# A change to a kernel

A Trainium2 kernel in raw Bass. Each change is traced through the code before it is run; then its result is given, and at the end why.

## The inputs

The reference program's inputs, by name, type and shape:

~~~text
L0_attn_x: float32 [8, 256, 128]
L0_attn_Wq: float32 [512, 128]
L0_attn_Wk: float32 [512, 128]
L0_attn_Wv: float32 [1024, 128]
L0_attn_Wg: float32 [1024, 128]
L0_attn_Wo: float32 [128, 1024]
L0_attn_gn_weight: float32 [1024]
L0_attn_gn_bias: float32 [1024]
L0_ffn_ln1_g: float32 [128]
L0_ffn_ln1_b: float32 [128]
L0_ffn_w_qkv: float32 [128, 384]
L0_ffn_b_qkv: float32 [384]
L0_ffn_w_o: float32 [128, 128]
L0_ffn_b_o: float32 [128]
L0_ffn_ln2_g: float32 [128]
L0_ffn_ln2_b: float32 [128]
L0_ffn_gate_w: float32 [128, 8]
L0_ffn_gate_b: float32 [8]
L0_ffn_W1: float32 [8, 128, 512]
L0_ffn_b1: float32 [8, 512]
L0_ffn_W2: float32 [8, 512, 128]
L0_ffn_b2: float32 [8, 128]
~~~

## The kernel

This version passes the check below. Parts that the changes do not touch are left out, as marked.

~~~python
from contextlib import ExitStack
import numpy as np
import concourse.bass as bass
from concourse import mybir
F32 = mybir.dt.float32
F32R = mybir.dt.float32r
U32 = mybir.dt.uint32
ALU = mybir.AluOpType
ACT = mybir.ActivationFunctionType
AX = mybir.AxisListType
P = 128
SEQ = 256
D = 128
CT = 4
CH = CT * P
CB = CH // SEQ
EPS = 1e-5
HA, DK = 16, 8
# ... lines 19 to 24 stand in the diff
        self.sem, self.per = sem, per
    def __call__(self, n, k):
        return n * self.per + k
def constants(NT):
    inv = (1.0 / np.float32(10000.0) ** (np.arange(0, DR, 2, dtype=np.float32) / np.float32(DR))).astype(np.float32)
    fr = np.arange(SEQ, dtype=np.float32)[:, None] * inv[None, :]
    emb = np.concatenate([fr, fr], -1)
    cos = np.tile(np.cos(emb).T, (2, 1)).astype(np.float32)
    sin = np.tile(np.sin(emb).T * np.where(np.arange(DR) < DR // 2, -1.0, 1.0)[:, None], (2, 1)).astype(np.float32)
    gamma = 1.0 - np.exp2(-5.0 - np.arange(HR, dtype=np.float64))
    s = np.arange(P)[:, None]
    dec = np.zeros((P, HR, 3 * P))
    for h in range(HR):
        rel = np.arange(P)[None, :] - s
        diag = np.where(rel >= 0, gamma[h] ** np.maximum(rel, 0), 0.0)
        dec[:, h, 0:P] = diag
# ... lines 41 to 53 stand in the diff
def laid_out(w):
    def strips(v):
        v = v.reshape(-1, GA, 4, 1, DK)
        return np.concatenate([v, v, v, np.zeros_like(v)], 3).reshape(-1, GA * P)
# ... lines 58 to 60 left out
    bqk = np.stack([strips(bias[k * D:(k + 1) * D]).reshape(GA, P).T for k in range(2)], 1)
# ... lines 62 to 76 left out
def build(nc, a, out):
    x_d = a["L0_attn_x"]
    NTOK = x_d.shape[0] * x_d.shape[1]
    NT = NTOK // P
    NCH = NTOK // CH
    ctx = ExitStack()
    scope = [ctx]
    with ctx:
        def sb(name, shape, dt=F32):
            return scope[0].enter_context(nc.sbuf_tensor(name, shape, dt))
        def sg(name, per):
            return Signal(ctx.enter_context(nc.semaphore(name)), per)
# ... lines 89 to 94 left out
        wkp = sb("wkp", [P, GA, 4, 4, DK])
        wo = sb("wo", [P, D])
        gate_w = sb("gate_w", [P, E])
        b2 = sb("b2", [E, D])
        bqk = sb("bqk", [P, 2, GA])
        bql = sb("bql", [P, 2, GA])
        bv_bc = sb("bv_bc", [P, D])
        bo_bc = sb("bo_bc", [P, D])
# ... lines 103 to 118 stand in the diff
        mv = sb("mv", [P, CT, 2])
        r1 = sb("r1", [P, CT])
        r12 = sb("r12", [P, CT])
        z = sb("z", [P, CT, D])
# ... lines 123 to 125 left out
        h2l = sb("h2l", [P, CH], F32R)
        hid = sb("hid", [P, 2, FT, CH])
        tmp = sb("tmp", [P, 2, CH])
        ew = sb("ew", [P, CT, E])
        xn = sb("xn", [P, CT, D])
        hT = sb("hT", [P, CH])
        tqk = sb("tqk", [P, 2, CH])
        hi = sb("hi", [P, 2, CH], F32R)
# ... lines 134 to 141 stand in the diff
        x1 = sb("x1", [P, CT, D])
        st2 = sb("st2", [P, CT, 6])
        mv2 = sb("mv2", [P, CT, 2])
        r2 = sb("r2", [P, CT])
# ... lines 146 to 152 left out
        ev = sb("ev", [P, CT])
        den = sb("den", [P, CT])
        gw1 = sb("gw1", [P, CT])
        gw2 = sb("gw2", [P, CT])
# ... lines 157 to 162 stand in the diff
        sc = sb("sc", [P, 2, 3 * P])
        ost = sb("ost", [P, 2, 2, 6])
        omv = sb("omv", [P, 2, 2, 2])
        ors = sb("ors", [P, 2, 3, 2])
        oh = sb("oh", [P, 2, 2, P])
        on = sb("on", [P, 2, SEQ])
        sg1 = sb("sg1", [P, HR, SEQ])
        zT = sb("zT", [P, SEQ])
        th = sb("th", [P, 2, 2 * SEQ])
        qkr = [sb("qr", [P, 2, 4, SEQ]), sb("kr", [P, 2, 4, SEQ])]
# ... lines 173 to 186 stand in the diff
            stat=8, rstd=1, z=4, chain_z=1).items()}
        r.update({k: sg("r_" + k, v) for k, v in dict(
            zTp=1, zT=1, qkp=4, qk=4, swap_q=64, swap_k=64, swap_sin=4, cos=4, rot=4, vp=4, vr=4, gp=4, th=4, sgT=4, scp=8, sc=8, op=8, ost=16, omv=16,
            chain=8, ors=8, shift=8, oh=16, ohTp=8, on=8, yT=8, wop=1, x_done=1).items()})
        swapped = r["swap_q"], r["swap_k"]
        stored = ctx.enter_context(nc.semaphore("stored"))
        passed = ctx.enter_context(nc.semaphore("passed"))
        x_flat = x_sb[:].rearrange("p n d -> p (n d)")
# ... lines 195 to 201 stand in the diff
            if rnd == 0:
                eng.pre(e, n0, 0)
            eng.turn(e, n0 - 1, -1, False, True, False)
            eng.steps(e, n0, 0, False, True)
            eng.turn(e, n0, 0, True, True, False)
            with e.Fori(1, NCH - 1) as c:
                eng.steps(e, c + n0, c, True, True)
                eng.turn(e, c + n0, c, True, True, True)
            last = n0 + NCH - 1
# ... lines 211 to 220 left out
        START, FILL = 2, 3
# ... lines 222 to 224 left out
            def fill(many):
                nonlocal piece
                for _ in range(many if on else 0):
                    do(piece)
                    piece += 1
# ... lines 230 to 269 left out
        class SpRet:
            @staticmethod
            def piece(e, s, c, bb, p, base=6):
                if p in (2, 4):
                    b = p // 2 - 1
                    e.wait_ge(r["qk"].sem, r["qk"](s, p))
                    for i in range(4):
                        lo, other = i * DR // 2, (i ^ 1) * DR // 2
                        e.dma_start(swap[lo:lo + DR // 2, b, :, :], qkr[b][other:other + DR // 2, bb, :, :]).then_inc(swapped[b].sem, 16)
# ... lines 279 to 284 left out
        def _(e):
            e.dma_start(x_sb[:, 0:CT, :], x_tok[:, 0:CT, :]).then_inc(ld["x0"], 16)
            for dst, src in (
                (ident[:], a["c_ident"]), (vec[:], a["vec"]), (wv[:], a["wv"]), (bqk[:], a["bqk"]), (bql[:], a["bql"]),
                (wqp[:].rearrange("p g j a k -> p (g j a k)"), a["wqp"]), (wkp[:].rearrange("p g j a k -> p (g j a k)"), a["wkp"]),
                (bv_bc[:], a["L0_ffn_b_qkv"][2 * D:3 * D].partition_broadcast(P)), (mask[:], a["c_mask"]),
            ):
# ... lines 292 to 298 stand in the diff
                e.dma_start(dst, src).then_inc(ld["late"], 16)
            e.dma_start(w1_in, a["w1"].rearrange("p x f -> p (x f)")).then_inc(ld["moe"], 16)
# ... lines 301 to 309 stand in the diff
                e.wait_ge(f["x_done"].sem, f["x_done"](c + NCH, 1))
                e.dma_start(out_tok[:, bass.ds(c * CT, CT), :], x_sb[:, bass.ds(c * CT, CT), :]).then_inc(stored, 16)
            e.wait_ge(stored, 16 * NCH)
        class PoolFfn:
            @staticmethod
            def pre(e, n, c):
                e.wait_ge(f["stat"].sem, f["stat"](n, 8))
                e.sem_inc(passed)
                e.tensor_scalar(ln_t[:, 0, :], mv[:, :, 1], 1.0, EPS, ALU.mult, ALU.add).then_inc(f["chain"].sem, 1)
                e.wait_ge(f["chain"].sem, f["chain"](n, 1))
                e.sem_inc(passed)
                e.tensor_tensor(r1[:], ln_t[:, 0, :], mhalf[:], ALU.pow).then_inc(f["chain"].sem, 1)
                e.wait_ge(f["chain"].sem, f["chain"](n, 2))
                e.sem_inc(passed)
                e.tensor_tensor(ln_t[:, 1, :], r1[:], r1[:], ALU.mult).then_inc(f["chain"].sem, 1)
                e.wait_ge(f["chain"].sem, f["chain"](n, 3))
                e.sem_inc(passed)
                e.tensor_tensor(ln_t[:, 2, :], ln_t[:, 1, :], mv[:, :, 1], ALU.mult).then_inc(f["chain"].sem, 1)
                e.wait_ge(f["chain"].sem, f["chain"](n, 4))
                e.sem_inc(passed)
                e.tensor_scalar(ln_t[:, 3, :], ln_t[:, 2, :], 1.0, EPS, ALU.mult, ALU.add).then_inc(f["chain"].sem, 1)
                e.wait_ge(f["chain"].sem, f["chain"](n, 5))
                e.sem_inc(passed)
                e.tensor_tensor(ln_t[:, 4, :], ln_t[:, 3, :], mhalf[:], ALU.pow).then_inc(f["chain"].sem, 1)
                e.wait_ge(f["chain"].sem, f["chain"](n, 6))
                e.sem_inc(passed)
                e.tensor_tensor(r12[:], r1[:], ln_t[:, 4, :], ALU.mult).then_inc(f["rstd"].sem, 1)
# ... lines 337 to 342 stand in the diff
                    e.sem_inc(passed)
                    e.tensor_scalar(ln_t[:, 5, :], mv2[:, :, 1], 1.0, EPS, ALU.mult, ALU.add).then_inc(f["chain2"].sem, 1)
                    e.wait_ge(f["chain2"].sem, f["chain2"](n, 1))
                    e.sem_inc(passed)
# ... lines 347 to 349 left out
            def piece(e, n, c, piece):
# ... lines 351 to 354 left out
                before = f["acc"] if x else f["acc0"]
                e.wait_ge(before.sem, before(n, x or 1))
                e.sem_inc(passed)
                xc = x_flat[:, bass.ds(c * CH, CH)]
                e.tensor_tensor(xc, xc, tmp[:, x % 2, :], ALU.add).then_inc((f["acc"] if x < E - 1 else f["x_done"]).sem, 1)
# ... lines 360 to 376 stand in the diff
                    PoolFfn.piece(e, n, c, piece)
        class PoolRet:
            @staticmethod
            def norm(e, c):
                e.wait_ge(r["stat"].sem, r["stat"](c, 8))
                e.sem_inc(passed)
                e.tensor_scalar(ln_t[:, 0, :], mv[:, :, 1], 1.0, EPS, ALU.mult, ALU.add).then_inc(r["chain_z"].sem, 1)
                e.wait_ge(r["chain_z"].sem, r["chain_z"](c, 1))
                e.sem_inc(passed)
                e.tensor_tensor(r1[:], ln_t[:, 0, :], mhalf[:], ALU.pow).then_inc(r["rstd"].sem, 1)
            @staticmethod
            def piece(e, s, c, bb, p, base=6):
                if p in SIN:
# ... lines 390 to 392 left out
                    e.tensor_tensor(part, part, cos[:].unsqueeze(1).broadcast_to([P, 2, SEQ]), ALU.mult).then_inc(r["cos"].sem, 1)
            @staticmethod
            def steps(e, c, steps, before, after):
                def group_rstd(u):
# ... lines 397 to 400 left out
                    e.tensor_scalar(ors[:, b, 0, :], omv[:, b, :, 1], 1.0, EPS, ALU.mult, ALU.add).then_inc(r["chain"].sem, 1)
                    e.wait_ge(r["chain"].sem, r["chain"](2 * c, u + 1))
                    e.sem_inc(passed)
                    e.tensor_tensor(ors[:, b, 1, :], ors[:, b, 0, :], mhalf[:, 0:2], ALU.pow).then_inc(r["ors"].sem, 1)
                def gate(u):
                    h, bb = u % HR, u // HR % 2
                    e.wait_ge(r["on"].sem, r["on"](2 * c, u + 1))
                    if h == 0:
                        e.wait_ge(r["sgT"].sem, r["sgT"](2 * c, 4 * (u // HR) + 4))
                    e.tensor_tensor(yT[:, bb, h, :], on[:, u % 2, :], sgT[bb][:, h, :], ALU.mult).then_inc(r["yT"].sem, 1)
                for u in steps:
                    if on_way(u - 4, before):
                        gate(u - 4)
                    planned(e, PoolRet, c, u, 0, before, after)
                    if on_way(u - 1, before):
                        group_rstd(u - 1)
                    planned(e, PoolRet, c, u, 1, before, after)
                    if u == 3 and after:
                        PoolRet.norm(e, c + 1)
                    if u == 3 and not after:
                        PoolFfn.pre(e, NCH, 0)
# ... lines 422 to 431 stand in the diff
                e.bn_stats(s_[:, t, :], src(t)).then_inc(sig.sem, 1)
            for t in range(CT):
                e.wait_ge(sig.sem, sig(n, t + 1))
                e.sem_inc(passed)
                e.bn_aggr(m_[:, t, :], s_[:, t, :]).then_inc(sig.sem, 1)
        class DveFfn:
# ... lines 438 to 441 left out
            def rows(e, n, c):
                e.wait_ge(f["stat"].sem, f["stat"](n, 8))
                e.wait_ge(f["rstd"].sem, f["rstd"](n, 1))
                for t in range(CT):
                    e.tensor_scalar(z[:, t, :], x_flat[:, bass.ds((c * CT + t) * D, D)], mv[:, t, 0:1], r12[:, t:t + 1],
                                    ALU.subtract, ALU.mult).then_inc(f["z"].sem, 1)
            @staticmethod
            def pre(e, n, c):
                DveFfn.stats(e, n, c)
                DveFfn.rows(e, n, c)
            @staticmethod
            def pack(e, n, i):
                e.wait_ge(f["hi"].sem, f["hi"](n, i + 1))
                e.wait_ge(f["tqk"].sem, f["tqk"](n, i + 1))
                e.scalar_tensor_tensor((kp if i % 2 else qp)[:, i // 2, :], hi[:, i % 2, :], mask[:, 1, i % 2:i % 2 + 1], tqk[:, i % 2, :],
                                       ALU.mult, ALU.add).then_inc(f["pack"].sem, 1)
# ... lines 458 to 470 stand in the diff
                                rec[:, s % 2, :, :].unsqueeze(3).broadcast_to([P, 2, 4, DK]), ALU.mult).then_inc(f["o_tm"].sem, 1)
            @staticmethod
            def biggest(e, n, s, pr, moe):
                e.wait_ge(f["s_ps"].sem, f["s_ps"](n, 2 * s + pr + 1))
                e.tensor_reduce(msp[:, s % 2, :, 64 * pr + AUG:64 * pr + AUG + 33:32].rearrange("p q j -> p j q"),
                                ps[:, score_banks(2 * s + pr, moe), :].rearrange("p j (q k) -> p j q k", q=2), AX.X, ALU.max, negate=True).then_inc(f["smax"].sem, 1)
            @staticmethod
            def piece(e, n, piece, alone=False):
# ... lines 479 to 482 left out
                if x == 0:
                    e.wait_ge(f["ew"].sem, f["ew"](n, 1))
                if x:
                    e.wait_ge(f["acc"].sem, f["acc"](n, max(x - 1, 1)))
                e.tensor_tensor(tmp[:, x % 2, :].rearrange("p (t d) -> p t d", d=D), ps[:, out_bank(x, alone), :].rearrange("p (t d) -> p t d", d=D),
                                ew[:, :, x:x + 1].broadcast_to([P, CT, D]), ALU.mult).then_inc(f["tmp"].sem, 1)
            @staticmethod
            def steps(e, n, c, moe, ahead):
                fill = filler(0, moe, lambda piece: DveFfn.piece(e, n - 1, piece))
                if not moe:
                    e.wait_ge(ld["x"], 16)
# ... lines 494 to 498 left out
                if not moe:
                    DveFfn.pack(e, n, 5)
                fill(START)
                for s in range(8):
                    bb, g = divmod(s, GA)
                    e.wait_ge(f["mTp"].sem, f["mTp"](n, s + 1))
                    e.tensor_tensor(qm[:, s % 2, :], ps[:, 5, 0:SEQ], qp[:, g, bb * SEQ:(bb + 1) * SEQ].bitcast(F32), ALU.add).then_inc(f["qm"].sem, 1)
                    if s < 7:
# ... lines 507 to 512 stand in the diff
                        DveFfn.pack(e, n, 6)
                        DveFfn.pack(e, n, 7)
                    if s == 0:
                        DveFfn.residual(e, n, c)
                    if ahead and s == 4:
                        DveFfn.stats(e, n + 1, c + 1)
                    if ahead and s == 6:
                        DveFfn.rows(e, n + 1, c + 1)
                    if not ahead and n < NCH:
                        if s == 4:
                            DveRet.stats(e, 0)
# ... lines 524 to 529 stand in the diff
                    if not moe and n == 0:
                        e.wait_ge(w1_high.sem, s + 1)
                        e.tensor_tensor(w1l[:, s, :], w1_in[:, s * FT * P:(s + 1) * FT * P], w1h[:, s, :].bitcast(F32), ALU.subtract).then_inc(w1_low.sem, 1)
            @staticmethod
            def turn(e, n, c, tail, head, moe):
                fill = filler(REST, moe, lambda piece: DveFfn.piece(e, n - 1, piece))
                def pack(*groups):
                    for i in groups if head else ():
# ... lines 538 to 547 stand in the diff
                    DveFfn.value_rows(e, n + 1, 2)
                if tail:
                    e.wait_ge(f["x1p"].sem, f["x1p"](n, 1))
                    e.wait_ge(f["xnb"].sem, f["xnb"](n, 1))
                    e.tensor_tensor(x1c, ps[:, 4, :], xn[:].rearrange("p t d -> p (t d)"), ALU.add).then_inc(f["x1"].sem, 1)
                    e.wait_ge(f["x1"].sem, f["x1"](n, 1))
                    norm_stats(e, n, lambda t: x1[:, t, :], st2, mv2, f["stat2"])
                pack(0, 1)
                fill(2)
                if tail:
                    e.wait_ge(f["stat2"].sem, f["stat2"](n, 8))
                    e.wait_ge(f["rstd2"].sem, f["rstd2"](n, 1))
                    for t in range(CT):
                        e.tensor_scalar(o_tm[:, t, :], x1[:, t, :], mv2[:, t, 0:1], r2[:, t:t + 1], ALU.subtract, ALU.mult).then_inc(f["z2"].sem, 1)
# ... lines 562 to 576 left out
                    e.tensor_tensor(h2l[:], h2n[:], h2h[:].bitcast(F32), ALU.subtract).then_inc(f["h2l"].sem, 1)
# ... lines 578 to 585 left out
                    e.wait_ge(f["ewn"].sem, f["ewn"](n, 1))
# ... lines 587 to 590 left out
                    e.tensor_copy(ew[:], ewn[:]).then_inc(f["ew"].sem, 1)
# ... lines 592 to 594 left out
                    e.tensor_scalar(xn[:, t, :], x_flat[:, bass.ds((c * CT + t) * D, D)], mv[:, t, 0:1], r1[:, t:t + 1], ALU.subtract, ALU.mult).then_inc(f["xn"].sem, 1)
# ... lines 596 to 624 left out
                e.tensor_tensor(ewn[:], ew_a[:], ew_b[:], ALU.add).then_inc(f["ewn"].sem, 1)
# ... lines 626 to 629 left out
        class DveRet:
# ... lines 631 to 636 left out
            def rows(e, c):
                e.wait_ge(r["stat"].sem, r["stat"](c, 8))
                e.wait_ge(r["rstd"].sem, r["rstd"](c, 1))
# ... lines 640 to 643 left out
            def piece(e, s, c, bb, p, base=6):
                bank = ps[:, base + p % 2, :]
# ... lines 646 to 656 left out
                    e.wait_ge(r["cos"].sem, r["cos"](s, 2 * b + i + 1))
                    e.tensor_tensor(part, part, swap[:, b, 2 * i:2 * i + 2, :], ALU.add).then_inc(r["rot"].sem, 1)
                if p in SILU:
                    i = SILU.index(p)
                    bank = ps[:, base + (9 + i) % 2, :]
# ... lines 662 to 664 left out
                if p == OUT[1]:
                    e.wait_ge(r["wop"].sem, r["wop"](s, 1))
                    xs = x_flat[:, bass.ds(s * (SEQ // P * D), SEQ // P * D)]
                    e.scalar_tensor_tensor(xs, ps[:, 5, 0:SEQ // P * D], 0.5, xs, ALU.mult, ALU.add).then_inc(r["x_done"].sem, 1)
            @staticmethod
            def steps(e, c, steps, before, after):
                def decayed(u):
                    e.wait_ge(r["scp"].sem, r["scp"](2 * c, u + 1))
                    wait_earlier(e, r["op"], 2 * c, u - 1)
                    e.tensor_tensor(sc[:, u % 2, :], ps[:, u % 2, 0:3 * P], decay[:, u % HR, :], ALU.mult).then_inc(r["sc"].sem, 1)
                def group_stats(u):
# ... lines 676 to 680 left out
                    for q in range(2):
                        e.wait_ge(r["ost"].sem, r["ost"](2 * c, 2 * u + q + 1))
                        e.sem_inc(passed)
                        e.bn_aggr(omv[:, b, q, :], ost[:, b, q, :]).then_inc(r["omv"].sem, 1)
                def group_shift(u):
# ... lines 686 to 691 stand in the diff
                    planned(e, DveRet, c, u, 0, before, after)
                    if on_way(u - 2, before):
                        group_shift(u - 2)
                    if on_way(u - 1, before):
                        group_stats(u - 1)
                    planned(e, DveRet, c, u, 1, before, after)
# ... lines 698 to 707 left out
        def _(e):
            e.wait_ge(ld["x0"], 16)
            run(e, DveFfn, DveRet)
        class ActFfn:
            @staticmethod
            def pre(e, n, c):
                pass
            @staticmethod
            def evac_out(e, n, s):
# ... lines 717 to 723 stand in the diff
                if x == E:
                    return
                e.wait_ge(f["zps"].sem, f["zps"](n, piece + 1))
                if k == 0 and x >= 2:
# ... lines 728 to 730 left out
            def steps(e, n, c, moe, ahead):
                fill = filler(0, moe, lambda piece: ActFfn.hidden(e, n - 1, piece))
                def grown(u):
                    e.wait_ge(f["st_ps"].sem, f["st_ps"](n, u + 1))
                    if u >= 2:
                        e.wait_ge(f["pv"].sem, f["pv"](n, u - 1))
                    e.activation(pt[:, u % 2, :, :], ps[:, 2:4, :], ACT.Exp, scale=float(DK) ** -0.5).then_inc(f["pexp"].sem, 1)
                fill(START)
# ... lines 739 to 753 stand in the diff
                def query_key(*groups):
                    for i in groups if head else ():
                        e.wait_ge(f["qkp"].sem, f["qkp"](n + 1, i + 1))
                        if i >= 2:
                            e.wait_ge(f["pack"].sem, f["pack"](n + 1, i - 1))
                        e.activation(hi[:, i % 2, :], ps[:, i % 4, :], ACT.Identity, bias=bqk[:, i % 2, i // 2:i // 2 + 1]).then_inc(f["hi"].sem, 1)
# ... lines 760 to 774 stand in the diff
                    e.wait_ge(f["h2Tp"].sem, f["h2Tp"](n, 1))
                    e.activation(h2n[:], ps[:, 5, :], ACT.Identity, scale=vec[:, G2:G2 + 1], bias=vec[:, L2B:L2B + 1]).then_inc(f["h2n"].sem, 1)
                query_key(4)
                fill(1)
                if tail:
# ... lines 780 to 782 left out
                if tail:
                    e.wait_ge(f["h2n"].sem, f["h2n"](n, 1))
                    e.activation(h2h[:], h2n[:], ACT.Identity).then_inc(f["h2h"].sem, 1)
                query_key(5, 6, 7)
                if tail:
                    e.wait_ge(f["ewTp"].sem, f["ewTp"](n, 1))
                    e.activation(ewT[:], ps[0:E, 5, :], ACT.Identity).then_inc(f["ewT"].sem, 1)
# ... lines 790 to 793 left out
        class ActRet:
            @staticmethod
            def piece(e, s, c, bb, p, base=6):
                bank = ps[:, base + p % 2, :]
                if p == 0:
                    e.wait_ge(r["zTp"].sem, r["zTp"](s, 1))
                    e.activation(zT[:], ps[:, 5, 0:SEQ], ACT.Identity).then_inc(r["zT"].sem, 1)
                if 1 <= p <= 4:
                    b, i = divmod(p - 1, 2)
                    e.wait_ge(r["qkp"].sem, r["qkp"](s, p))
# ... lines 804 to 809 stand in the diff
                    i = p - 9
                    e.wait_ge(r["gp"].sem, r["gp"](s, i + 1))
                    wait_earlier(e, r["sgT"], s, i - 1)
                    e.activation(th[:, i % 2, :], bank, ACT.Tanh, scale=0.5).then_inc(r["th"].sem, 1)
            @staticmethod
            def steps(e, c, steps, before, after):
# ... lines 816 to 838 left out
        def transposes(e, dst, src, sig):
            for t in range(CT):
                last = e.transpose(dst(t), src(t), ident[:])
            last.then_inc(sig.sem, 1)
        class PeFfn:
            @staticmethod
            def pre(e, n, c):
                pass
# ... lines 847 to 849 left out
                    e.wait_ge(f["tqk"].sem, f["tqk"](n, i - 3))
                wp = (wkp if i % 2 else wqp)[:, i // 2, :, :, :].rearrange("p j a k -> p (j a k)")
                e.matmul(ps[:, i % 4, :], wp, hT[:], start=True, stop=True).then_inc(f["qkp"].sem, 1)
            @staticmethod
            def value_rows(e, n, bank):
                for t in range(CT):
                    last = e.matmul(ps[:, bank, t * D:(t + 1) * D], hT[:, t * P:(t + 1) * P], wv[:], start=True, stop=True)
                last.then_inc(f["vps"].sem, 1)
            @staticmethod
            def scores(e, n, s, pr, moe):
                bb, g = divmod(s, GA)
# ... lines 861 to 863 left out
                    e.wait_ge(f["pack"].sem, f["pack"](n, 8))
                elif s < GA and pr == 0 and not moe:
                    e.wait_ge(f["pack"].sem, f["pack"](n, 2 * s + 2))
                if u == 2 and not moe:
                    e.wait_ge(f["tqk"].sem, f["tqk"](n, 6))
                if u:
                    e.wait_ge(f["smax"].sem, f["smax"](n, u if moe or u == 1 else u - 1))
                bank = ps[:, score_banks(u, moe), :]
                for q in range(2):
                    for jj in range(2):
                        j = 32 * (2 * pr + jj)
                        last = e.matmul(bank[:, jj, q * SEQ:(q + 1) * SEQ], qp[j:j + 32, g, lo + q * P:lo + (q + 1) * P],
                                        kp[j:j + 32, g, lo:lo + SEQ], start=True, stop=True)
                last.then_inc(f["s_ps"].sem, 1)
            @staticmethod
            def scores_t(e, n, s, pr):
                bb, g = divmod(s, GA)
                lo = bb * SEQ
                u = 2 * s + pr
                if u:
                    e.wait_ge(f["pexp"].sem, f["pexp"](n, u))
                else:
                    e.wait_ge(f["tqk"].sem, f["tqk"](n, 8))
                if pr == 0:
                    e.wait_ge(f["qm"].sem, f["qm"](n, s + 1))
                for q in range(2):
                    for jj in range(2):
                        j = 32 * (2 * pr + jj)
                        last = e.matmul(ps[:, 2 + jj, q * SEQ:(q + 1) * SEQ], kp[j:j + 32, g, lo + q * P:lo + (q + 1) * P],
                                        qm[j:j + 32, s % 2, :], start=True, stop=True)
                last.then_inc(f["st_ps"].sem, 1)
            @staticmethod
            def values(e, n, s, pr):
# ... lines 897 to 911 stand in the diff
                e.wait_ge(f["ou"].sem, f["ou"](n, s + 1))
# ... lines 913 to 919 stand in the diff
                x, k = divmod(piece, 4)
                if x < E:
                    if piece == 0:
                        e.wait_ge(f["h2l"].sem, f["h2l"](n, 1))
# ... lines 924 to 927 left out
                    parts = ((w1h, h2h), (w1l, h2h), (w1h, h2l))
                    for i, (w, h) in enumerate(parts):
                        last = e.matmul(ps[:, hidden_bank(piece, alone), :], w[:, x, k * P:(k + 1) * P], h[:], start=(i == 0), stop=(i == 2))
                    last.then_inc(f["zps"].sem, 1)
                if x:
                    if k == 0:
# ... lines 934 to 936 left out
                        else:
                            e.wait_ge(f["ew"].sem, f["ew"](n, 1))
                    for i in range(FT):
                        last = e.matmul(ps[:, out_bank(x - 1, alone), k * D:(k + 1) * D], hid[:, (x - 1) % 2, i, k * P:(k + 1) * P], w2[:, x - 1, i, :],
# ... lines 941 to 944 left out
            def steps(e, n, c, moe, ahead):
# ... lines 946 to 953 left out
                if not moe:
                    PeFfn.query_key(e, n, 6)
                    PeFfn.query_key(e, n, 7)
                    PeFfn.value_rows(e, n, 4)
                for s in range(8):
                    e.wait_ge(f["smax"].sem, f["smax"](n, 2 * s + 2))
                    if s >= 2:
                        e.wait_ge(f["o_tm"].sem, f["o_tm"](n, s - 1))
                    for q in range(2):
                        last = e.transpose(ps[:, 5, q * P:(q + 1) * P], msp[:, s % 2, q, :], ident[:])
                    last.then_inc(f["mTp"].sem, 1)
# ... lines 965 to 996 stand in the diff
                if head:
                    e.wait_ge(f["hT"].sem, f["hT"](n + 1, 1))
                if head and tail:
                    PeFfn.value_rows(e, n + 1, 2)
                if tail:
                    e.wait_ge(f["o_tm"].sem, f["o_tm"](n, 8))
# ... lines 1003 to 1015 stand in the diff
                fill(1)
                if tail:
                    e.wait_ge(f["z2"].sem, f["z2"](n, 4))
                    transposes(e, lambda t: ps[:, 5, t * P:(t + 1) * P], lambda t: o_tm[:, t, :], f["h2Tp"])
                query_key(4)
                if tail:
                    e.wait_ge(f["h2n"].sem, f["h2n"](n, 1))
                    for t in range(CT):
                        last = e.matmul(ps[:, 4, t * E:(t + 1) * E], h2n[:, t * P:(t + 1) * P], gate_w[:], start=True, stop=True)
                    last.then_inc(f["lgp"].sem, 1)
# ... lines 1026 to 1031 left out
                if tail:
                    e.wait_ge(f["ewn"].sem, f["ewn"](n, 1))
                    for t in range(CT):
                        last = e.transpose(ps[0:E, 5, t * P:(t + 1) * P], ewn[:, t, :], ident[:])
                    last.then_inc(f["ewTp"].sem, 1)
                fill(1)
                if tail:
                    e.wait_ge(f["ewT"].sem, f["ewT"](n, 1))
                    for t in range(CT):
                        last = e.matmul(ps[:, 4, t * D:(t + 1) * D], ewT[:, t * P:(t + 1) * P], b2[:], start=True, stop=True)
# ... lines 1042 to 1047 left out
        class PeRet:
# ... lines 1049 to 1053 left out
                    e.wait_ge(r["vr"].sem, r["vr"](s, p - 4))
# ... lines 1055 to 1057 left out
            def piece(e, s, c, bb, p, base=6):
                if p in OUT:
# ... lines 1060 to 1062 left out
                    for h in range(HR):
                        last = e.matmul(ps[:, 5, t * D:(t + 1) * D], yT[:, bb, h, t * P:(t + 1) * P], rwo[:, h, :], start=(h == 0), stop=(h == HR - 1))
# ... lines 1065 to 1069 left out
                bank = ps[:, base + p % 2, :]
# ... lines 1071 to 1076 left out
                if p == 0:
# ... lines 1078 to 1080 left out
                    for t in range(2):
                        last = e.transpose(ps[:, 5, t * P:(t + 1) * P], z[:, 2 * bb + t, :], ident[:])
                    last.then_inc(r["zTp"].sem, 1)
                elif p <= 4:
                    if p == 1:
                        e.wait_ge(r["zT"].sem, r["zT"](s, 1))
                    for k in range(2):
                        last = e.matmul(bank[:, k * SEQ:(k + 1) * SEQ], rw[:, 2 * (p - 1) + k, :], zT[:], start=True, stop=True)
                    last.then_inc(r["qkp"].sem, 1)
# ... lines 1090 to 1093 left out
                else:
                    for k in range(2):
                        last = e.matmul(bank[:, k * SEQ:(k + 1) * SEQ], rw[:, 16 + 2 * (p - 9) + k, :], zT[:], start=True, stop=True)
                    last.then_inc(r["gp"].sem, 1)
            @staticmethod
            def steps(e, c, steps, before, after):
                def scores(u):
                    h, bb = u % HR, u // HR % 2
# ... lines 1102 to 1108 left out
                def values(u):
                    h, bb, b = u % HR, u // HR % 2, u % 2
                    e.wait_ge(r["sc"].sem, r["sc"](2 * c, u + 1))
                    if h == 0:
                        e.wait_ge(r["vr"].sem, r["vr"](2 * c, 4 * (u // HR) + 4))
                    wait_earlier(e, r["oh"], 2 * c, 2 * u - 2)
                    v = [vr[:, bb, k, h * P:(h + 1) * P] for k in range(2)]
                    e.matmul(ps[:, 2 + b, 0:P], sc[:, b, 0:P], v[0], start=True, stop=True)
                    e.matmul(ps[:, 2 + b, P:2 * P], sc[:, b, P:2 * P], v[0], start=True, stop=False)
                    e.matmul(ps[:, 2 + b, P:2 * P], sc[:, b, 2 * P:3 * P], v[1], start=False, stop=True).then_inc(r["op"].sem, 1)
                def normed_t(u):
                    e.wait_ge(r["oh"].sem, r["oh"](2 * c, 2 * u + 2))
                    wait_earlier(e, r["on"], 2 * c, u)
                    for q in range(2):
                        last = e.transpose(ps[:, 4, q * P:(q + 1) * P], oh[:, u % 2, q, :], ident[:])
# ... lines 1124 to 1149 left out
~~~

## The check

Each version is built for the chip and then run in the instruction-level simulator with its race detector on. The run must end, and the outputs must be finite and agree with the reference within bounds. A version can fail by a data race, a semaphore race, a deadlock, NaN or inf, wrong values, a read of memory that it has not written, or a refusal by the build. The simulator fills memory that was never written with NaN and refuses most reads of bytes that still belong to an earlier tile.

## Change 1, to the kernel above

~~~diff
--- before.py
+++ after.py
@@ -19,6 +19,9 @@
 GA = 4
 E, FT = 8, 4
 HR, DR = 8, 64
+VW = 2 * DK + 1
+VAT = [sum(VW * (4 - i) for i in range(j)) for j in range(5)]
+VGR = VAT[4]
 AUG = 24
 class Signal:
     def __init__(self, sem, per):
@@ -41,13 +44,19 @@
         dec[:, h, P:2 * P] = gamma[h] ** (rel + P)
         dec[:, h, 2 * P:] = diag
     dec *= DR ** -0.5
+    fold = np.zeros((4 * VW, 4 * 2 * DK), np.float32)
+    for j in range(4):
+        for k in range(DK + 1):
+            fold[VW * (3 - j) + k, 2 * DK * j + k] = 1.0
+        for k in range(DK):
+            fold[VW * (3 - j) + DK + 1 + k, 2 * DK * j + k] = 1.0
     mask = np.zeros((P, 2, 2), np.float32)
     for j in range(4):
         mask[32 * j + 16:32 * j + 24, 0, 0] = 1.0
         mask[32 * j + 8:32 * j + 16, 0, 1] = 1.0
     mask[:, 1, :] = 1.0 - 2.0 * mask[:, 0, :]
     return {
-        "c_ident": np.eye(P, dtype=np.float32), "c_cos": cos, "c_sin": sin,
+        "c_ident": np.eye(P, dtype=np.float32), "c_cos": cos, "c_sin": sin, "c_fold": fold,
         "c_decay": dec.astype(np.float32).reshape(P, HR * 3 * P),
         "c_iota": np.tile(np.arange(E, dtype=np.float32), (P, 1)), "c_mask": mask,
     }
@@ -103,16 +112,18 @@
         gb_bc = sb("gb_bc", [P, E])
         vec = sb("vec", [P, 52])
         ident = sb("ident", [P, P])
+        fold = sb("fold", [4 * VW, 4 * 2 * DK])
         cos = sb("cos", [P, SEQ])
         sin = sb("sin", [P, SEQ])
-        decay = sb("decay", [P, HR, 3 * P])
         iota = sb("iota", [P, E])
         mask = sb("mask", [P, 2, 2])
         rw = sb("rw", [P, 24, P])
         rwo = sb("rwo", [P, HR, D])
         mhalf = sb("mhalf", [P, CT])
         B1, GNW, GNB, G1, L1B, G2, L2B = 0, 32, 40, 48, 49, 50, 51
-        vaug = sb("vaug", [P, CT, HA, 32])
+        vaug = sb("vaug", [P, CT, GA * VGR + 3 * VW], F32R)
+        vgroups = vaug[:, :, 0:GA * VGR].rearrange("p t (g k) -> p t g k", g=GA)
+        vcol = sb("vcol", [P, VGR])
         msp = sb("msp", [P, 2, 2, P])
         ln_t = sb("ln_t", [P, 6, CT])
         st = sb("st", [P, CT, 6])
@@ -134,8 +145,7 @@
         qp = sb("qp", [P, GA, CH], F32R)
         kp = sb("kp", [P, GA, CH], F32R)
         qm = sb("qm", [P, 2, SEQ], F32R)
-        pt = sb("pt", [P, 2, 2, 2 * SEQ])
-        ou = sb("ou", [P, 2, SEQ])
+        ou = sb("ou", [4 * VW, 2, SEQ])
         rec = sb("rec", [P, 2, 2, 4])
         o_tm = sb("o_tm", [P, CT, D])
         oT = sb("oT", [P, CH])
@@ -157,6 +167,9 @@
         ew_a = sb("ew_a", [P, CT, E])
         ew_b = sb("ew_b", [P, CT, E])
         ewn = sb("ewn", [P, CT, E])
+        pt = sb("pt", [P, 2, 2, 2 * SEQ])
+        ph = sb("ph", [P, 2, 2, 2 * SEQ], F32R)
+        pl = sb("pl", [P, 2, 2, 2 * SEQ], F32R)
         ffn_only.close()
         scope[0] = ctx
         yT = sb("yT", [P, 2, HR, SEQ])
@@ -173,14 +186,15 @@
         swap = sb("swap", [P, 2, 4, SEQ])
         vr = sb("vr", [P, 2, 2, HR * P])
         sgT = [sb("sg0", [P, HR, SEQ]), sg1]
+        decay = sb("decay", [P, HR, 3 * P])
         ps = ctx.enter_context(nc.psum_tensor("ps", [P, 8, 512], F32))
-        ld = {k: ctx.enter_context(nc.semaphore("ld_" + k)) for k in ("x0", "x", "w", "late", "moe", "r")}
+        ld = {k: ctx.enter_context(nc.semaphore("ld_" + k)) for k in ("x0", "x", "w", "late", "moe", "r", "decay")}
         zeroed = sg("zeroed", 0)
         w1_high = sg("w1_high", 0)
         w1_low = sg("w1_low", 0)
         f = {k: sg("f_" + k, v) for k, v in dict(
-            stat=8, rstd=1, xn=4, z=4, xnb=1, hTp=1, hT=1, qkp=8, tqk=8, hi=8, pack=8, vps=1, vaug=1,
-            s_ps=16, smax=16, mTp=8, qm=8, st_ps=16, pexp=16, pv=16, ou=8, oqp=8, rec=8, o_tm=8, oTp=1, oT=1,
+            stat=8, rstd=1, xn=4, z=4, xnb=1, hTp=1, hT=1, qkp=8, tqk=8, hi=8, pack=8, vps=1, vaug=4,
+            s_ps=16, smax=16, mTp=8, qm=8, st_ps=16, pexp=16, phigh=16, plow=16, vrow=1, vhigh=4, pv=16, ou=8, oqp=8, rec=8, o_tm=8, oTp=1, oT=1,
             x1p=1, x1=1, stat2=8, rstd2=1, z2=4, h2Tp=1, h2n=1, h2h=1, h2l=1, lgp=1, lg=1, top=4, tix=4, dv=2, ev=1, gw=3, ewab=8,
             ewn=1, ew=1, ewTp=1, ewT=1, half=1, b2p=1, acc0=1, zps=32, hid=32, outp=8, tmp=8, acc=7, x_done=1, chain=6, chain2=1).items()}
         r = {k: sg("r_" + k, v) for k, v in dict(
@@ -195,7 +209,7 @@
         x_tok = x_d.rearrange("b (t p) d -> p (b t) d", p=P)
         w1_in = hid[:].rearrange("p b k t -> p (b k t)")
         out_tok = out.rearrange("b (t p) d -> p (b t) d", p=P)
-        NLD_W, NLD_LATE, NLD_MOE, NLD_R = 9, 6, 2, 5
+        NLD_W, NLD_LATE, NLD_MOE, NLD_R = 9, 7, 2, 4
         block = ctx.enter_context(nc.Block())
         def run_ffn(e, eng, rnd):
             n0 = rnd * NCH
@@ -292,7 +306,7 @@
                 e.dma_start(dst, src).then_inc(ld["w"], 16)
             e.dma_start(x_sb[:, CT:, :], x_tok[:, CT:, :]).then_inc(ld["x"], 16)
             for dst, src in (
-                (iota[:], a["c_iota"]), (wo[:], a["L0_ffn_w_o"]), (gate_w[:], a["L0_ffn_gate_w"]),
+                (iota[:], a["c_iota"]), (wo[:], a["L0_ffn_w_o"]), (fold[:], a["c_fold"]), (gate_w[:], a["L0_ffn_gate_w"]),
                 (bo_bc[:], a["L0_ffn_b_o"].partition_broadcast(P)), (gb_bc[:], a["L0_ffn_gate_b"].partition_broadcast(P)),
                 (b2[:], a["L0_ffn_b2"]),
             ):
@@ -301,9 +315,10 @@
             e.dma_start(w2[:], a["w2"]).then_inc(ld["moe"], 16)
             e.dma_start(rw[:], a["rw"]).then_inc(ld["r"], 16)
             e.dma_start(rwo[:], a["rwo"]).then_inc(ld["r"], 16)
-            e.dma_start(decay[:], a["c_decay"].rearrange("p (h k) -> p h k", h=HR)).then_inc(ld["r"], 16)
             e.dma_start(cos[:], a["c_cos"]).then_inc(ld["r"], 16)
             e.dma_start(sin[:], a["c_sin"]).then_inc(ld["r"], 16)
+            e.wait_ge(f["pv"].sem, f["pv"](NCH - 1, 16))
+            e.dma_start(decay[:], a["c_decay"].rearrange("p (h k) -> p h k", h=HR)).then_inc(ld["decay"], 16)
             start_ret(e, SpRet)
             run_ret(e, SpRet)
             with e.Fori(0, NCH) as c:
@@ -337,6 +352,8 @@
             @staticmethod
             def turn(e, n, c, tail, head, moe):
                 fill = filler(REST, moe, lambda piece: PoolFfn.piece(e, n - 1, c - 1, piece))
+                if tail:
+                    PoolFfn.high(e, n, 15)
                 fill(3)
                 if tail:
                     e.wait_ge(f["stat2"].sem, f["stat2"](n, 8))
@@ -360,17 +377,27 @@
             @staticmethod
             def steps(e, n, c, moe, ahead):
                 fill = filler(0, moe, lambda piece: PoolFfn.piece(e, n - 1, c - 1, piece))
-                fill(START + FILL)
-                if not moe:
-                    e.wait_ge(ld["late"], 16 * NLD_LATE)
-                e.wait_ge(f["xn"].sem, f["xn"](n, 4))
-                e.tensor_tensor(xn[:], xn[:], bo_bc[:].unsqueeze(1).broadcast_to([P, CT, D]), ALU.add).then_inc(f["xnb"].sem, 1)
-                fill(4 * FILL)
-                if ahead:
-                    PoolFfn.pre(e, n + 1, c + 1)
-                elif n < NCH:
-                    PoolRet.norm(e, 0)
-                fill(3 * FILL)
+                fill(START)
+                for s in range(8):
+                    if s:
+                        PoolFfn.high(e, n, 2 * s - 1)
+                    if s == 1:
+                        if not moe:
+                            e.wait_ge(ld["late"], 16 * NLD_LATE)
+                        e.wait_ge(f["xn"].sem, f["xn"](n, 4))
+                        e.tensor_tensor(xn[:], xn[:], bo_bc[:].unsqueeze(1).broadcast_to([P, CT, D]), ALU.add).then_inc(f["xnb"].sem, 1)
+                    fill(FILL - 1)
+                    PoolFfn.high(e, n, 2 * s)
+                    fill(1)
+                    if s == 5 and ahead:
+                        PoolFfn.pre(e, n + 1, c + 1)
+                    elif s == 5 and n < NCH:
+                        PoolRet.norm(e, 0)
+            @staticmethod
+            def high(e, n, u):
+                e.wait_ge(f["pexp"].sem, f["pexp"](n, u + 1))
+                e.sem_inc(passed)
+                e.tensor_copy(ph[:, u % 2, :, :], pt[:, u % 2, :, :]).then_inc(f["phigh"].sem, 1)
             @staticmethod
             def experts(e, n, c):
                 for piece in range(PIECES):
@@ -422,10 +449,16 @@
         @block.gpsimd
         def _(e):
             e.memset(mhalf[:], -0.5).then_inc(zeroed.sem, 1)
-            e.memset(vaug[:], 0.0).then_inc(zeroed.sem, 1)
+            e.memset(vcol[:], 0.0).then_inc(zeroed.sem, 1)
             e.memset(msp[:], 0.0).then_inc(zeroed.sem, 1)
             e.wait_ge(zeroed.sem, 3)
-            e.memset(vaug[:, :, :, DK:DK + 1], 1.0).then_inc(zeroed.sem, 1)
+            for j in range(4):
+                one = VAT[j + 1] - DK - 1
+                e.memset(vcol[:, one:one + 1], 1.0).then_inc(zeroed.sem, 1)
+            e.wait_ge(zeroed.sem, 7)
+            for t in range(CT):
+                e.tensor_copy(vgroups[:, t, :, :], vcol[:].unsqueeze(1).broadcast_to([P, GA, VGR])).then_inc(zeroed.sem, 1)
+            e.tensor_copy(vaug[:, :, GA * VGR:], vcol[:, 0:3 * VW].unsqueeze(1).broadcast_to([P, CT, 3 * VW])).then_inc(zeroed.sem, 1)
             run(e, PoolFfn, PoolRet)
         def norm_stats(e, n, src, s_, m_, sig):
             for t in range(CT):
@@ -458,13 +491,26 @@
             @staticmethod
             def value_rows(e, n, bank):
                 e.wait_ge(f["vps"].sem, f["vps"](n, 1))
-                e.tensor_tensor(vaug[:, :, :, 0:DK], ps[:, bank, :].rearrange("p (t h k) -> p t h k", t=CT, k=DK),
-                                bv_bc[:].rearrange("p (h k) -> p h k", k=DK).unsqueeze(1).broadcast_to([P, CT, HA, DK]), ALU.add).then_inc(f["vaug"].sem, 1)
+                e.tensor_tensor(z[:], ps[:, bank, :].rearrange("p (t d) -> p t d", t=CT),
+                                bv_bc[:].unsqueeze(1).broadcast_to([P, CT, D]), ALU.add).then_inc(f["vrow"].sem, 1)
+                v = z[:].rearrange("p t (g j k) -> p t g j k", j=4, k=DK)
+                e.wait_ge(f["vrow"].sem, f["vrow"](n, 1))
+                e.sem_inc(passed)
+                for j in range(4):
+                    e.tensor_copy(vgroups[:, :, :, VAT[j + 1] - VW:VAT[j + 1] - VW + DK], v[:, :, :, j, :]).then_inc(f["vhigh"].sem, 1)
+                e.wait_ge(f["vhigh"].sem, f["vhigh"](n, 4))
+                for j in range(4):
+                    e.tensor_tensor(vgroups[:, :, :, VAT[j + 1] - DK:VAT[j + 1]], v[:, :, :, j, :],
+                                    vgroups[:, :, :, VAT[j + 1] - VW:VAT[j + 1] - VW + DK].bitcast(F32), ALU.subtract).then_inc(f["vaug"].sem, 1)
+            @staticmethod
+            def low(e, n, u):
+                e.wait_ge(f["phigh"].sem, f["phigh"](n, u + 1))
+                e.tensor_tensor(pl[:, u % 2, :, :], pt[:, u % 2, :, :], ph[:, u % 2, :, :].bitcast(F32), ALU.subtract).then_inc(f["plow"].sem, 1)
             @staticmethod
             def weigh(e, n, s):
                 bb, g = divmod(s, GA)
                 e.wait_ge(f["oqp"].sem, f["oqp"](n, s + 1))
-                o = ps[:, 5, 0:SEQ].rearrange("p (q j k) -> p q j k", q=2, k=32)
+                o = ps[:, 5, 0:P].rearrange("p (q j k) -> p q j k", q=2, j=4)
                 e.reciprocal(rec[:, s % 2, :, :], o[:, :, :, DK]).then_inc(f["rec"].sem, 1)
                 e.wait_ge(f["rec"].sem, f["rec"](n, s + 1))
                 e.tensor_tensor(o_tm[:, 2 * bb:2 * bb + 2, 32 * g:32 * g + 32].rearrange("p q (j k) -> p q j k", k=DK), o[:, :, :, 0:DK],
@@ -507,6 +553,8 @@
                         DveFfn.biggest(e, n, s + 1, 0, moe)
                     if s == 0 and not moe:
                         DveFfn.value_rows(e, n, 4)
+                    if s:
+                        DveFfn.low(e, n, 2 * s - 1)
                     if s < 7:
                         DveFfn.biggest(e, n, s + 1, 1, moe)
                     if s == 1 and not moe:
@@ -524,6 +572,7 @@
                         if s == 6:
                             DveRet.rows(e, 0)
                     fill(FILL - 1)
+                    DveFfn.low(e, n, 2 * s)
                     if s:
                         DveFfn.weigh(e, n, s - 1)
                     fill(1)
@@ -538,10 +587,11 @@
                         DveFfn.pack(e, n + 1, i)
                 if not tail:
                     e.wait_ge(ld["w"], 16 * NLD_W)
-                    e.wait_ge(zeroed.sem, 4)
+                    e.wait_ge(zeroed.sem, 12)
                 xc = x_flat[:, bass.ds(c * CH, CH)] if tail else None
                 x1c = x1[:].rearrange("p t d -> p (t d)")
                 if tail:
+                    DveFfn.low(e, n, 15)
                     DveFfn.weigh(e, n, 7)
                 fill(1)
                 if head and tail:
@@ -686,6 +736,8 @@
                     b = u % 2
                     e.wait_ge(r["ors"].sem, r["ors"](2 * c, u + 1))
                     e.scalar_tensor_tensor(ors[:, b, 2, :], omv[:, b, :, 0], -1.0, ors[:, b, 1, :], ALU.mult, ALU.mult).then_inc(r["shift"].sem, 1)
+                if not before:
+                    e.wait_ge(ld["decay"], 16)
                 for u in steps:
                     if on_way(u, before):
                         decayed(u)
@@ -717,7 +769,7 @@
                 e.wait_ge(f["pv"].sem, f["pv"](n, 2 * s + 2))
                 if s >= 2:
                     e.wait_ge(f["oqp"].sem, f["oqp"](n, s - 1))
-                e.activation(ou[:, s % 2, :], ps[:, 4, 0:SEQ], ACT.Identity).then_inc(f["ou"].sem, 1)
+                e.activation(ou[:, s % 2, :], ps[0:4 * VW, 4, 0:SEQ], ACT.Identity).then_inc(f["ou"].sem, 1)
             @staticmethod
             def hidden(e, n, piece, alone=False):
                 x, k = divmod(piece, 4)
@@ -739,15 +791,14 @@
                 for s in range(8):
                     fill(1)
                     grown(2 * s)
+                    fill(1)
                     if s:
                         ActFfn.evac_out(e, n, s - 1)
-                    fill(1)
                     grown(2 * s + 1)
                     fill(FILL - 2)
                     if not moe and n == 0:
                         e.wait_ge(ld["moe"], 16 * NLD_MOE)
                         e.activation(w1h[:, s, :], w1_in[:, s * FT * P:(s + 1) * FT * P], ACT.Identity).then_inc(w1_high.sem, 1)
-                ActFfn.evac_out(e, n, 7)
             @staticmethod
             def turn(e, n, c, tail, head, moe):
                 fill = filler(REST, moe, lambda piece: ActFfn.hidden(e, n - 1, piece))
@@ -760,15 +811,18 @@
                         e.activation(tqk[:, i % 2, :], ps[:, i % 4, :], ACT.Identity, scale=mask[:, 0, i % 2:i % 2 + 1], bias=bql[:, i % 2, i // 2:i // 2 + 1]).then_inc(f["tqk"].sem, 1)
                 if not tail:
                     e.wait_ge(ld["w"], 16 * NLD_W)
+                fill(1)
                 if head:
                     e.wait_ge(f["hTp"].sem, f["hTp"](n + 1, 1))
                     e.activation(hT[:], ps[:, 3, :], ACT.Identity, scale=vec[:, G1:G1 + 1], bias=vec[:, L1B:L1B + 1]).then_inc(f["hT"].sem, 1)
+                if tail:
+                    ActFfn.evac_out(e, n, 7)
                 fill(1)
                 if tail:
                     e.wait_ge(f["oTp"].sem, f["oTp"](n, 1))
                     e.activation(oT[:], ps[:, 5, :], ACT.Identity).then_inc(f["oT"].sem, 1)
                 query_key(0, 1)
-                fill(2)
+                fill(1)
                 query_key(2, 3)
                 fill(1)
                 if tail:
@@ -804,6 +858,8 @@
                     e.activation(qkr[b][:, bb, 2 * i:2 * i + 2, :], bank.rearrange("p (h t) -> p h t", h=2), ACT.Identity).then_inc(r["qk"].sem, 1)
                 if 5 <= p <= 8:
                     i = p - 5
+                    if p == 5 and base == 2:
+                        e.wait_ge(f["h2l"].sem, f["h2l"](NCH - 1, 1))
                     e.wait_ge(r["vp"].sem, r["vp"](s, i + 1))
                     e.activation(vr[:, bb, i // 2, (i % 2) * 512:(i % 2 + 1) * 512], bank, ACT.Identity).then_inc(r["vr"].sem, 1)
                 if 9 <= p <= 12:
@@ -897,15 +953,17 @@
                 bb, g = divmod(s, GA)
                 u = 2 * s + pr
                 if u == 0:
-                    e.wait_ge(f["vaug"].sem, f["vaug"](n, 1))
-                e.wait_ge(f["pexp"].sem, f["pexp"](n, u + 1))
+                    e.wait_ge(f["vaug"].sem, f["vaug"](n, 4))
+                e.wait_ge(f["plow"].sem, f["plow"](n, u + 1))
                 if pr == 0 and s:
                     e.wait_ge(f["ou"].sem, f["ou"](n, s))
                 for jj in range(2):
                     j = 2 * pr + jj
-                    for k in range(2):
-                        last = e.matmul(ps[32 * j:32 * j + 32, 4, 0:SEQ], vaug[:, 2 * bb + k, 4 * g + j, :], pt[:, u % 2, jj, k * SEQ:(k + 1) * SEQ],
-                                        start=(k == 0), stop=(k == 1), tile_position=(0, 32 * j))
+                    parts = [p[:, u % 2, jj, k * SEQ:(k + 1) * SEQ] for p in (ph, pl) for k in range(2)]
+                    for i, p in enumerate(parts):
+                        at, rows = g * VGR + VAT[j], VW * (4 - j if j < 3 else 4)
+                        last = e.matmul(ps[0:rows, 4, 0:SEQ], vaug[:, 2 * bb + i % 2, at:at + rows], p,
+                                        start=(j == 0 and i == 0), stop=(j == 3 and i == 3))
                 last.then_inc(f["pv"].sem, 1)
             @staticmethod
             def out_t(e, n, s):
@@ -913,7 +971,7 @@
                 if s == 7:
                     e.wait_ge(f["o_tm"].sem, f["o_tm"](n, 7))
                 for q in range(2):
-                    last = e.transpose(ps[:, 5, q * P:(q + 1) * P], ou[:, s % 2, q * P:(q + 1) * P], ident[:])
+                    last = e.matmul(ps[:, 5, q * P // 2:(q + 1) * P // 2], ou[:, s % 2, q * P:(q + 1) * P], fold[:], start=True, stop=True)
                 last.then_inc(f["oqp"].sem, 1)
             @staticmethod
             def expert_piece(e, n, piece, alone=False):
@@ -965,32 +1023,39 @@
                     if s < 7:
                         PeFfn.scores(e, n, s + 1, 0, moe)
                     fill(1)
+                    if s:
+                        PeFfn.values(e, n, s - 1, 0)
                     PeFfn.scores_t(e, n, s, 0)
-                    if s:
-                        PeFfn.values(e, n, s - 1, 1)
                     if s < 7:
                         PeFfn.scores(e, n, s + 1, 1, moe)
                     fill(1)
+                    if s:
+                        PeFfn.values(e, n, s - 1, 1)
                     PeFfn.scores_t(e, n, s, 1)
-                    fill(FILL - 3)
+                    fill(FILL - 2)
+                    if s == 1 and not moe:
+                        e.wait_ge(ld["late"], 16 * NLD_LATE)
                     if s:
                         PeFfn.out_t(e, n, s - 1)
-                    PeFfn.values(e, n, s, 0)
-                    fill(1)
-                PeFfn.values(e, n, 7, 1)
+                PeFfn.values(e, n, 7, 0)
             @staticmethod
             def turn(e, n, c, tail, head, moe):
                 fill = filler(REST, moe, lambda piece: PeFfn.expert_piece(e, n - 1, piece))
                 def query_key(*groups):
                     for i in groups if head else ():
                         if i == 2 and tail:
-                            e.wait_ge(f["vaug"].sem, f["vaug"](n + 1, 1))
+                            e.wait_ge(f["vaug"].sem, f["vaug"](n + 1, 4))
                         PeFfn.query_key(e, n + 1, i)
                 if not tail:
                     e.wait_ge(ld["w"], 16 * NLD_W)
+                fill(1)
+                if tail:
+                    e.wait_ge(f["pexp"].sem, f["pexp"](n, 16))
                 if head:
                     e.wait_ge(f["z"].sem, f["z"](n + 1, 4))
                     transposes(e, lambda t: ps[:, 3, t * P:(t + 1) * P], lambda t: z[:, t, :], f["hTp"])
+                if tail:
+                    PeFfn.values(e, n, 7, 1)
                 fill(1)
                 if tail:
                     PeFfn.out_t(e, n, 7)
@@ -1003,13 +1068,12 @@
                     transposes(e, lambda t: ps[:, 5, t * P:(t + 1) * P], lambda t: o_tm[:, t, :], f["oTp"])
                 query_key(0)
                 if tail:
-                    e.wait_ge(ld["late"], 16 * NLD_LATE)
                     e.wait_ge(f["oT"].sem, f["oT"](n, 1))
                     for t in range(CT):
                         last = e.matmul(ps[:, 4, t * D:(t + 1) * D], oT[:, t * P:(t + 1) * P], wo[:], start=True, stop=True)
                     last.then_inc(f["x1p"].sem, 1)
                 query_key(1)
-                fill(2)
+                fill(1)
                 query_key(2, 3)
                 if not tail:
                     return
~~~

### Trace

1. Hunks in order.
 - VW=17, VAT=[0,68,119,153,170], VGR=170; `c_fold` [68,64].
 - SBUF: `fold` added; `decay` moved behind `sgT`; `vaug` becomes [P,4,731] F32R; `vcol` added; `ou` cut to 68 partitions; `pt` moved, `ph`/`pl` added at the end of the `ffn_only` scope.
 - Semaphores: `ld["decay"]`, `phigh`, `plow`, `vrow`, `vhigh`; `vaug` 1 to 4 per chunk. NLD_LATE 7, NLD_R 4.
 - SP: `fold` load; `decay` load behind `pv`.
 - Pool: `high`, reordered `steps`, new initialisation (`zeroed` 12).
 - DVE: `value_rows` through `z`, `low`, `weigh` on 16-wide strips, decay wait.
 - Act: `evac_out` moved and cut to 68 rows; fills moved; h2l wait before `vr`.
 - PE: `values` accumulates four heads in bank 4; `out_t` is a matmul with `fold`; order of `steps` and `turn`.

2. Does the stationary slice put each head on the rows that `fold` expects? Starts are `g*170+VAT[j]`, and values sit at `VAT[j+1]-17`.
 - j=0: columns 0..67, value at 51, row 51; fold row 17*3=51.
 - j=1: 68..118, value at 102, row 34; fold 34.
 - j=2: 119..152, value at 136, row 17; fold 17.
 - j=3: 153..220, value at 153, row 0; fold 0. Columns 170..220 are the next group's first 51, all zero, or for g=3 the tail 680..730, which is 3*VW wide.

 The one stands at `VAT[j+1]-9`, offset 8, and fold sends it to column 16j+8, where `o[:, :, :, DK]` reads. Low parts at offset 9+k fold onto column k. The arithmetic agrees.

3. Is the accumulation group sound? `start=(j == 0 and i == 0)` covers 68 rows, hence quadrants 0-2 of bank 4. The other 15 matmuls have start False and write at most 68 rows over the same 256 columns. The Trainium skill says a first matmul clears bits over the bank and written quadrants and later ones add where bits are set. Between pr=0 and pr=1 the PE writes other banks only: 2, 3 and the score banks. `evac_out` reads after `pv(n, 2*s+2)`, and the next start waits `ou(n, s)`. It holds.

4. Is everything in `vaug` written first? Pool: three memsets (3), four ones (7), four group copies and one tail (12); DVE waits `zeroed` 12. Groups cover 680 columns and the tail 51. Outputs are F32R views, so the F32R operands are produced as such. PE waits `vaug(n,4)`, which follows DVE's wait. No gap. `fold` is one of the 7 loads of `late`, and PE waits for `late` at s==1 before `out_t(0)`.

5. Can `value_rows` clobber `z` while PE transposes it? The writer waits `vps`; PE issues those matmuls after `hT(n+1)`, which waits `hTp`. So the transposes have finished. The next `rows` write is on DVE at s==6, after `value_rows`' reads and behind its wait on `stat` 8, which DVE instructions issued after those reads raise. Within `value_rows`, reads of `z` follow `vrow` and reads of the high parts follow `vhigh` 4. In `turn` the write to `vaug` comes after `weigh(n,7)`, which needs `oqp` 8, `ou` 8 and `pv` 16, so old readers are done.

6. Buffers `pt`, `ph`, `pl`, two slots each. `grown(u)` for u>=2 waits `pv(n,u-1)`, unit u-2 complete. That unit waited `plow`, which waited `phigh`, so both readers of `pt` are done, and so are PE's reads of `ph` and `pl`. For u=0,1 of the next chunk, Act has passed `evac_out(n,7)`, hence `pv` 16. Closed by that wait.

7. Does the new order lock? Trip s=1: PE `values(0,0)` needs `plow` 1, issued at the end of DVE trip 0; `scores_t(1,0)` needs `pexp` 2, from Act trip 0. `values(0,1)` needs `plow` 2: DVE `low(1)` stands before `biggest(2,1)`, and needs `phigh` 2, from Pool's `high(1)`, which waits for `pexp` 2. Act `evac_out(0)` waits `pv` 2, which PE reaches after its second fill, and Act's second hidden piece stands before it. Trip 4 is the same with units 6 to 9: `grown(8)` needs unit 6, issued just before `scores_t(4,0)`. At s=7 PE ends with `values(7,0)`, needing `plow` 15 (DVE `low(14)`) and `ou` 7 (Act before `grown(15)`). In `turn`, Pool `high(15)` and DVE `low(15)` come first, so `values(7,1)` runs, then `evac_out(7)`, `out_t(7)`, `weigh(7)`. No cycle.

8. Fill counts: per s, PE 1+1+1, Act 1+1+1, Pool 2+1, DVE 2+1, all 3. In `turn`, PE and Act gain a fill and reduce a fill(2) to 1. PE's third piece now precedes `out_t`, while DVE's third follows `weigh`. Could that piece need DVE's same piece? Some of its waits are among left-out lines; the shown structure has `outp` once per four pieces, and a wait on an earlier piece is met. Pool's `norm`/`pre` at s==5 follows DVE stats at s==4 and precedes rows at s==6; `xn` from s==0 is ready for Pool at s==1.

9. Bank 5: `out_t(s-1)` overwrites the transposed maxima, but `scores_t(s,0)` already waited `qm(s+1)`. The next transpose waits `o_tm`. Reading 128 columns matches 2*64 written. No bank conflict.

10. Aliasing with retention. `decay` overlays `ffn_only` space; with roughly 98 KiB-scale ends for both lists it falls on the newest tail, `pl`. SP waits `pv(NCH-1,16)`, which follows all reads of `pt`, `ph`, `pl`. DVE waits `ld["decay"]` 16 before the first use. Moving `pt` also pulls `o_tm`, `x1` and the gating scratch about 8 KiB lower, under `swap` and the first half of `vr`. `swap` is written after `qk`, behind PE work issued after its `o_tm` transposes. For `vr`, Act waits `h2l(NCH-1,1)`. Whether every scratch reader lies before that wait or before PE's `vp` depends on left-out lines (the start of retention, the gating and the scope's start). The printed PE order has `ewn` awaited in `turn`, which is behind the gating chain, so no race is shown.

11. In round two, `pl` overwrites `decay` behind DVE's wait on `phigh`, and `pt` over `vr` is written after PE's scores. Persistent growth is 256+3504+680=4440 bytes; the total cannot be formed. Legality: Pool copies are SBUF only, DVE's paired SBUF inputs start at partition 0, all PSUM writes are 4-byte, and outputs have at most 256 columns. The Trainium skill does not forbid a 51-column stationary operand.

12. No printed line gives a fault. The riskiest new access is Act's write of `vr` over moved FFN scratch, closed as far as printed by the `h2l` wait and PE's wait on `ewn`. The forecast is a pass, with residual risk in that overlap and in space.

Verdict before the run: it passes the check (chance of passing: 70 in 100).

### Result

The version failed with a data race.

~~~text
RaceCondition: Single-core race (core 0)
WRITE(vr) without proper synchronization with prior op READ(ewn) which is DVE instruction #560, but this WRITE is only synchronized with DVE instructions through #557.
Prior Instruction I-2729 : DVE TensorCopy out=[dt.float32@ew_set:[[32, 128], [1, 32]]] in=[dt.float32@ewn_set:[[32, 128], [1, 32]]]  update:S[f_ew]++1
Current Instruction I-5603 : ACT Activation wait:S[r_vp]>=4 out=[dt.float32@vr_set+1536:[[4096, 128], [1, 512]]] in=[dt.float32@ps_set+1024:[[4096, 128], [1, 512]], 0, 1, 0] func=ActivationFunctionType.Identity  update:S[r_vr]++1
~~~

## Trying a fix

Steps 10 and 12 name this overlap but count it closed by the `h2l` wait and PE's wait on `ewn`. The READ is DVE #560, the copy of `ewn` into `ew`. The WRITE at `vr_set+1536` is group `p == 8` on bank 2, with `bb` 0 and `base` 2. ACT has waited for `f["h2l"](NCH-1, 1)`, and its knowledge of DVE ends at #557. The `h2l` subtraction stands before the copy in the code. PE's wait on `ewn` proves that `ewn` was produced, not that DVE has read it again. Moving `pt` behind `ewn` laid this scratch under the first half of `vr`, and the added wait is one signal too early. A repair must order the write after the copy, whose own signal is `f["ew"]`. Waiting for it at `p == 5` guards all four groups and, since DVE runs in order, still covers `h2l`.

~~~diff
--- before.py
+++ after.py
@@ -860,5 +860,5 @@
                     i = p - 5
                     if p == 5 and base == 2:
-                        e.wait_ge(f["h2l"].sem, f["h2l"](NCH - 1, 1))
+                        e.wait_ge(f["ew"].sem, f["ew"](NCH - 1, 1))
                     e.wait_ge(r["vp"].sem, r["vp"](s, i + 1))
                     e.activation(vr[:, bb, i // 2, (i % 2) * 512:(i % 2 + 1) * 512], bank, ACT.Identity).then_inc(r["vr"].sem, 1)
~~~

The wait now counts the increment of the very copy that raced, and the earlier gating reads precede it on DVE. Later `ew` increments follow the counted ones on the same queue, so no semaphore race should come. No space changes. The new risk is a lock, if the left-out lines before the copy need a later ACT instruction, which is unlikely because the copy belongs to the last turn. A later reader of other moved scratch could still show. Chance of passing: 82 in 100.

The patched version passed the check.

The run confirms that the `ew` wait orders the `vr` write after the copy and that nothing locks; the patched version was not run on a chip. It cures the fault. It gives up the overlap of groups 5 to 7 with that copy, which no message showed they need. "the earlier gating reads precede it on DVE" rests on left-out lines, as does "the copy belongs to the last turn". "one signal too early" is not shown as a count: the message leaves DVE #558 and #559 between the last ordered instruction and the copy, and most lines between `h2l` and the copy are left out. No other printed place needs mending.

## Why change 1 failed

The rule comes from the code and the message: a write into reused bytes must be ordered after the last read of them. Before the change `pt`, 8192 bytes, lay ahead of this scratch, so the copy's bytes met a `bb` 1 write, 2048 elements later in `vr`. Likely the `sgT` wait in the `bb` 0 gate pieces protected that write. On a chip the failing order is a real hazard, and wrong gate weights could follow (not run).

The trace in hindsight. Step 10 placed the scratch under the first half of `vr`, then closed with "the printed PE order has `ewn` awaited in `turn`, which is behind the gating chain, so no race is shown". It took the producer's signal for the last reader's. Listing every reader of `ewn` would have shown the copy. Step 12 repeated the false closure.

Step 10's "98 KiB-scale ends" and its placing of `decay` on `pl` rest on no sum. Step 11's 4440 bytes adds up, but omits the 8*384*4 = 12288 bytes of `decay` that leave the persistent list, and its second-round overlap claim was not derived. Step 3's list of banks written between the two halves was also incomplete: a `fill(1)` stands between `PeFfn.values(e, n, s - 1, 0)` and `PeFfn.values(e, n, s - 1, 1)`, and the banks of its expert pieces are not printed. Step 8 misplaces a piece: in PE's `turn` only two `fill(1)` calls stand before `PeFfn.out_t(e, n, 7)`, and the third piece comes after it, behind `query_key(1)`. The patched version leaves those lines as they were and passed.

To carry over. When a buffer moves within a scope whose bytes are reused, list each engine's last access to every buffer that shifts under a later write, and check that the write is ordered after all of them, by their own signals or by any chain of waits that follows their completion. The producer's signal alone does not show that a reader has finished.
